# A change to a kernel

A Trainium2 kernel in Tile for eight cores. Each change is traced through the code before it is run; then its result is given, and at the end why.

## The inputs

From the reference program:

~~~python
kernel_name = 'mk_cond_resid_d4_seqx_r4_5d671f'
~~~

The reference program's inputs, by name, type and shape, before any split over the cores:

~~~text
x: bfloat16 [128, 64, 1024]
cond_128: bfloat16 [128, 128]
fside_S_0: bfloat16 [64]
L0_cond_weight: bfloat16 [64, 16, 9]
L0_cond_c_weight: bfloat16 [64, 128]
L1_cond_W0: bfloat16 [128, 128]
L1_cond_b0: bfloat16 [128]
L1_cond_W1: bfloat16 [128, 128]
L1_cond_b1: bfloat16 [128]
L1_cond_W2: bfloat16 [128, 8]
L1_cond_b2: bfloat16 [8]
L1_cond_weight: bfloat16 [8, 64, 64, 1]
L1_cond_bias_k: bfloat16 [8, 64]
L2_cond_W0: bfloat16 [128, 128]
L2_cond_b0: bfloat16 [128]
L2_cond_W1: bfloat16 [128, 128]
L2_cond_b1: bfloat16 [128]
L2_cond_W2: bfloat16 [128, 8]
L2_cond_b2: bfloat16 [8]
L2_cond_weight: bfloat16 [8, 64, 64, 1]
L2_cond_bias_k: bfloat16 [8, 64]
L3_cond_W0: bfloat16 [128, 128]
L3_cond_b0: bfloat16 [128]
L3_cond_W1: bfloat16 [128, 128]
L3_cond_b1: bfloat16 [128]
L3_cond_W2: bfloat16 [128, 8]
L3_cond_b2: bfloat16 [8]
L3_cond_weight: bfloat16 [8, 64, 64, 1]
L3_cond_bias_k: bfloat16 [8, 64]
~~~

## The kernel

This version passes the check below.

~~~python
import ml_dtypes
import numpy as np
import concourse.bass as bass
from concourse import libnrt, mybir
from concourse.libnrt import PhysicalAddress
BF = mybir.dt.bfloat16
F32 = mybir.dt.float32
ACTF = mybir.ActivationFunctionType
ALU = mybir.AluOpType
AX = mybir.AxisListType
ENG = mybir.EngineType
L = 1024
NP = 8
NS = 16
R8 = ("core_a", "core_b", "hbm")
def input_shard_spec():
    return {"x": (R8, None, None), "cond_128": (R8, None)}
C_ID, C_ME, C_MH, C_SEL, C_END = 0, 128, 136, 152, 256
def _consts():
    p = np.arange(128)
    t = np.zeros((128, C_END))
    t[:, C_ID : C_ID + 128] = np.eye(128)
    t[:, C_ME : C_ME + 8] = p[:, None] // 16 == np.arange(8)[None, :]
    t[:, C_MH : C_MH + 16] = p[:, None] % 16 == np.arange(16)[None, :]
    t[:, C_SEL : C_SEL + 48] = p[:, None] == np.arange(48)[None, :] // 16
    return t.astype(ml_dtypes.bfloat16)
def _bc(ap, dims):
    return bass.AP(ap.tensor, ap.offset, [list(ap.ap[0])] + [list(d) for d in dims])
def kernel(tc, ins, outs):
    nc = tc.nc
    table = nc.inline_tensor(_consts(), name="ktable")
    with (
        tc.tile_pool(name="sb", bufs=1) as sb,
        tc.tile_pool(name="ps", bufs=1, space=bass.MemoryType.PSUM) as ps,
        tc.manual_schedule(engines={ENG.PE, ENG.Activation, ENG.DVE, ENG.SP, ENG.Pool}),
    ):
        _body(tc, nc, ins, outs[0], table, sb, ps)
def _body(tc, nc, ins, out, table, sb, ps):
    x = ins["x"]
    W = lambda l, n: ins["L%d_cond_%s" % (l + 1, n)]
    cores = list(range(8))
    S, A, G, V = nc.sync, nc.scalar, nc.gpsimd, nc.vector
    mm = nc.tensor.matmul
    cst = sb.tile([128, C_END], BF, name="cst")
    cond = sb.tile([16, 128], BF, name="cond")
    w0 = sb.tile([128, 3, 128], BF, name="w0")
    w1 = sb.tile([128, 3, 128], BF, name="w1")
    w2 = sb.tile([128, 3, 8], BF, name="w2")
    brow = sb.tile([128, 264], BF, name="brow")
    fcol = sb.tile([64, 1], BF, name="fcol")
    cw = sb.tile([64, 16, 9], BF, name="cw")
    ccw = sb.tile([64, 128], BF, name="ccw")
    wn = sb.tile([64, 8, 64], BF, name="wn")
    w23 = sb.tile([128, 2, 256], BF, name="w23")
    bkx = sb.tile([128, 3, 64], BF, name="bkx")
    xs = [sb.tile([128, L + 8], BF, name="xs%d" % p) for p in range(NP)]
    xd = lambda p: x[2 * p : 2 * p + 2].rearrange("s c l -> (s c) l")
    h1p = sb.tile([128, 3, 48], BF, name="h1p")
    ee = sb.tile([128, 8, 16], BF, name="ee")
    dg = sb.tile([128, 48], BF, name="dg")
    dummy = sb.tile([1, 1], F32, name="dummy")
    zero = sb.tile([128, 128], BF, name="zero")
    V.memset(zero[:], 0.0)
    V.memset(dummy[:], 0.0)
    V.memset(brow[:], 0.0)
    V.memset(bkx[:], 0.0)
    V.memset(h1p[:], 0.0)
    V.memset(ee[:], 0.0)
    V.memset(dg[:], 0.0)
    for p in range(NP):
        if p < NP - 1:
            V.memset(xs[p][:, 0:4], 0.0)
        V.memset(xs[p][:, L + 4 : L + 8], 0.0)
    A.activation(dummy[:], dummy[:], ACTF.Gelu)
    def lb(eng, l, which):
        c0, c1 = {"b0": (0, 128), "b1": (128, 256), "b2": (256, 264)}[which]
        eng.dma_start(out=brow[l : l + 1, c0:c1], in_=W(l, which)[:].unsqueeze(0))
    def lw(eng, l, which):
        t = {"W0": w0, "W1": w1, "W2": w2}[which]
        eng.dma_start(out=t[:, l, :], in_=W(l, which)[:, :])
    def lbk(eng, l):
        t = bkx[:, l]
        dst = bass.AP(t.tensor, t.offset, [[t.ap[0][0] * 16, 8], [1, 64]])
        eng.dma_start(out=dst, in_=W(l, "bias_k")[:, :])
    def lx(eng, p):
        eng.dma_start(out=xs[p][:, 4 : L + 4], in_=xd(p))
    S.dma_start(out=cond[:], in_=ins["cond_128"][:, :])
    S.dma_start(out=cst[:], in_=table[:, :])
    G.dma_start(out=cw[:], in_=ins["L0_cond_weight"][:, :, :])
    for l in range(3):
        lw(S, l, "W0")
        lb(G, l, "b0")
    lw(S, 0, "W1")
    lw(S, 1, "W1")
    lx(S, 0)
    lw(S, 2, "W1")
    lb(S, 2, "b1")
    lb(G, 0, "b1")
    lb(G, 1, "b1")
    lb(G, 0, "b2")
    lw(S, 0, "W2")
    lw(S, 1, "W2")
    lw(G, 2, "W2")
    lb(S, 2, "b2")
    lb(G, 1, "b2")
    S.dma_start(out=wn[:], in_=W(0, "weight")[:, :, :, 0].rearrange("k o i -> o k i"))
    for l in (1, 2):
        S.dma_start(out=w23[:, l - 1], in_=W(l, "weight")[:, :, :, 0].rearrange("k (h l) i -> (k h) (l i)", h=16))
    G.dma_start(out=ccw[:], in_=ins["L0_cond_c_weight"][:, :])
    lbk(G, 0)
    lx(G, 1)
    lbk(G, 1)
    lbk(S, 2)
    fs = ins["fside_S_0"][:]
    G.dma_start(out=fcol[:], in_=bass.AP(fs.tensor, fs.offset, [[1, 64], [1, 1]]))
    for p in range(2, NP - 1):
        lx(S, p)
    ident = cst[:, C_ID : C_ID + 128]
    sel = cst[:, C_SEL : C_SEL + 48]
    def bank(tag):
        return ps.tile([128, 512], F32, tag=tag, name=tag, bufs={"f": 4, "cv": 3, "m": 1}[tag])
    pd = bank("cv")
    def warm(n, cols=512):
        for _ in range(n):
            mm(pd[:, 0:cols], lhsT=zero[:], rhs=_bc(zero[:], [[0, cols // 128], [1, 128]]), start=True, stop=True)
    cT = sb.tile([128, NS], BF, name="cT")
    h0 = sb.tile([128, 48], BF, name="h0")
    warm(5)
    pc = bank("f")
    mm(pc[:, 0:16], lhsT=cond[:], rhs=cst[0:16, C_ID : C_ID + 16], start=True, stop=True)
    V.tensor_copy(cT[:], pc[:, 0:16])
    warm(1)
    ex = sb.tile([64, 9, 2, 64], BF, name="ex")
    wc = sb.tile([128, 9, 64], BF, name="wc")
    cwv = cw[:]
    for k0, k1 in ((0, 5), (5, 9)):
        V.tensor_tensor(
            ex[:, k0:k1, 0].rearrange("p k (g c) -> p k g c", g=4),
            bass.AP(cwv.tensor, cwv.offset + k0, [list(cwv.ap[0]), [1, k1 - k0], [0, 4], [9, 16]]),
            _bc(cst[0:64, C_ME : C_ME + 4], [[0, k1 - k0], [1, 4], [0, 16]]),
            op=ALU.mult,
        )
    V.tensor_tensor(ex[:, 4, 0], ex[:, 4, 0], cst[0:64, C_ID : C_ID + 64], op=ALU.add)
    V.tensor_copy(ex[:, :, 1], ex[:, :, 0])
    def mlp(w, src, b, fill):
        ph = bank("f")
        for l in range(3):
            mm(ph[:, 16 * l : 16 * l + 16], lhsT=w[:, l, :], rhs=src(l), start=l == 0, stop=False, skip_group_check=True)
            fill(l)
        mm(ph[:, 0:48], lhsT=b, rhs=sel, start=False, stop=True, skip_group_check=True)
        return ph
    ph = mlp(w0, lambda l: cT[:], brow[:, 0:128], lambda l: warm(1, (512, 384, 128)[l]))
    A.activation(h0[:], ph[:, 0:48], ACTF.Gelu)
    for k0, k1 in ((0, 5), (5, 9)):
        pt = bank("cv")
        for k in range(k0, k1):
            mm(
                pt[:, 64 * (k - k0) : 64 * (k - k0) + 64],
                lhsT=ex[:, k].rearrange("p d c -> p (d c)"),
                rhs=cst[0:64, C_ID : C_ID + 64],
                start=True,
                stop=True,
            )
        n = k1 - k0
        V.tensor_copy(wc[:, k0:k1], pt[:, 0 : 64 * n].rearrange("p (k o) -> p k o", k=n))
    ys = [sb.tile([128, 512], BF, name="ys%d" % n) for n in range(NS)]
    res = [sb.tile([128, L], BF, name="res%d" % p) for p in range(NP)]
    cvb = {}
    cp = lambda eng: A.copy if eng is A else V.tensor_copy
    def conv(p, k0, k1):
        if k0 == 0:
            cvb[p] = [bank("cv"), bank("cv")]
        for k in range(k0, k1):
            for s, j in ((0, 0), (1, 1), (0, 1), (1, 0)):
                h = slice(64 * s, 64 * s + 64)
                mm(
                    cvb[p][s][64 * j : 64 * j + 64, :],
                    lhsT=wc[h, k, :],
                    rhs=xs[p][h, 512 * j + k : 512 * j + k + 512],
                    start=k == 0,
                    stop=k == 8,
                )
    def cevac(p, s, eng):
        cp(eng)(ys[2 * p + s][:], cvb[p][s][:])
    ph1 = mlp(w1, lambda l: h0[:, 16 * l : 16 * l + 16], brow[:, 128:256], lambda l: None)
    A.activation(_bc(h1p[:], [[64, 3], [1, 16]]), ph1[:, 0:48].rearrange("p (l n) -> p l n", l=3), ACTF.Gelu)
    conv(0, 0, 4)
    pl = bank("f")
    for l in (0, 1, 2):
        mm(pl[0:48, 0:8], lhsT=h1p[:, l, :], rhs=w2[:, l, :], start=l == 0, stop=False)
    mm(pl[0:48, 0:8], lhsT=sel, rhs=brow[:, 256:264], start=False, stop=True)
    conv(0, 4, 8)
    nmax = sb.tile([48, 1], F32, name="nmax")
    ssum = sb.tile([48, 1], F32, name="ssum")
    rsum = sb.tile([48, 1], F32, name="rsum")
    V.tensor_reduce(nmax[:], pl[0:48, 0:8], axis=AX.X, op=ALU.max, negate=True)
    A.activation(ee[0:48], _bc(pl[0:48, 0:8], [[1, 8], [0, 16]]), ACTF.Exp, bias=nmax[:], accum_out=ssum[:])
    wt = sb.tile([128, 4, 64], BF, name="wt")
    wnv = wn[:]
    pt = bank("f")
    for lo in range(4):
        mm(
            pt[:, 64 * lo : 64 * lo + 64],
            lhsT=bass.AP(wnv.tensor, wnv.offset + lo, [list(wnv.ap[0]), [4, 128]]),
            rhs=cst[0:64, C_ID : C_ID + 64],
            start=True,
            stop=True,
        )
    A.copy(wt[:].rearrange("p a o -> p (a o)"), pt[:, 0:256])
    V.reciprocal(rsum[:], ssum[:])
    V.tensor_scalar(dg[0:48, :], cst[0:48, C_ID : C_ID + 48], rsum[:], 16.0, op0=ALU.mult, op1=ALU.mult)
    pa = bank("f")
    mm(pa[:, 0:48], lhsT=ee[:].rearrange("p k h -> p (k h)"), rhs=dg[:], start=True, stop=True)
    conv(0, 8, 9)
    pas = sb.tile([128, 48], BF, name="pas")
    b1 = sb.tile([64, NS, 64], BF, name="b1")
    b2t = sb.tile([64, NS, 64], BF, name="b2t")
    b3t = sb.tile([64, NS, 64], BF, name="b3t")
    pr = sb.tile([64, NS, 64], BF, name="pr")
    mb = sb.tile([128, NS, 64], BF, name="mb")
    bm = sb.tile([64, 2, NS], BF, name="bm")
    ob = sb.tile([128, NP], F32, name="ob")
    ccT = sb.tile([128, 64], BF, name="ccT")
    cb = sb.tile([64, NS], BF, name="cb")
    pm = bank("m")
    class Chain:
        def __init__(self, n0, c, raw1=False):
            self.raw1 = raw1
            self.n0, self.c, self.w = n0, c, 64 * c
            self.att = sb.tile([128, 3, 16, c], BF, name="att%d" % n0)
        def attg(self, src, l0=0, l1=3):
            n0, c, nl = self.n0, self.c, l1 - l0
            V.tensor_tensor(
                self.att[:, l0:l1],
                _bc(cst[:, C_MH : C_MH + 16], [[0, nl], [1, 16], [0, c]]),
                _bc(src[:, 16 * l0 + n0 : 16 * l0 + n0 + 1], [[16, nl], [0, 16], [1, c]]),
                op=ALU.mult,
            )
        def place(self, l):
            return getattr(self, "MAB"[l])
        def agg(self, *ls, seed=True):
            for l in ls:
                t = bank("f")
                setattr(self, "MAB"[l], t)
                if seed:
                    mm(
                        t[0:64, 0 : self.w],
                        lhsT=ident[:, 0:64],
                        rhs=_bc(cst[:, C_ID : C_ID + 1], [[1, 4], [4, 16], [0, self.c]]),
                        start=True,
                        stop=False,
                        skip_group_check=True,
                    )
            g = 16 * self.c
            for l in ls:
                for lo in range(4):
                    mm(
                        self.place(l)[0:64, g * lo : g * lo + g],
                        lhsT=w23[:, l - 1, 64 * lo : 64 * lo + 64] if l else wt[:, lo, :],
                        rhs=self.att[:, l].rearrange("p h n -> p (h n)"),
                        start=not seed,
                        stop=not seed or lo == 3,
                        skip_group_check=True,
                    )
        def aevac(self, l, eng, add=False):
            dst = {0: b1, 1: b2t, 2: b3t}[l][:, self.n0 : self.n0 + self.c, :].rearrange("p n (h l) -> p n h l", h=16)
            src = _bc(self.place(l)[0:64, 0:1], [[1, self.c], [self.c, 16], [16 * self.c, 4]])
            if not add:
                cp(eng)(dst, src)
            else:
                V.tensor_tensor(dst, src, _bc(cst[0:64, C_ID : C_ID + 1], [[0, self.c], [4, 16], [1, 4]]), op=ALU.add)
        def qmm(self):
            for i in range(self.c):
                n, o = self.n0 + i, self.w + 64 * i
                d = self.A[0:64, o : o + 64]
                mm(d, lhsT=b2t[:, n, :], rhs=b1[:, n, :], start=True, stop=not self.raw1, skip_group_check=True)
                if self.raw1:
                    mm(d, lhsT=b2t[:, n, :], rhs=cst[0:64, C_ID : C_ID + 64], start=False, stop=True, skip_group_check=True)
        def qevac(self, eng):
            cp(eng)(
                pr[:, self.n0 : self.n0 + self.c, :],
                self.A[0:64, self.w : 2 * self.w].rearrange("p (n o) -> p n o", n=self.c),
            )
        def mmm(self):
            for i in range(self.c):
                n, o = self.n0 + i, self.w + 64 * i
                for d in range(2):
                    mm(self.M[64 * d : 64 * d + 64, o : o + 64], lhsT=pr[:, n, :], rhs=b3t[:, n, :], start=True, stop=True, skip_group_check=True)
        def mevac(self, eng):
            cp(eng)(
                mb[:, self.n0 : self.n0 + self.c, :],
                self.M[:, self.w : 2 * self.w].rearrange("p (n o) -> p n o", n=self.c),
            )
        def bias2(self):
            a, b = self.n0, self.n0 + self.c
            mm(pm[0:64, 112 + a : 112 + b], lhsT=bkx[:, 1, :], rhs=pas[:, 16 + a : 16 + b], start=True, stop=False, skip_group_check=True)
            for n in range(a, b):
                mm(pm[0:64, 112 + n : 113 + n], lhsT=b2t[:, n, :], rhs=bm[:, 0, n : n + 1], start=False, stop=True, skip_group_check=True)
        def b2evac(self, eng):
            cp(eng)(bm[:, 1, self.n0 : self.n0 + self.c], pm[0:64, 112 + self.n0 : 112 + self.n0 + self.c])
        def bias3(self):
            c = self.c // 2
            o = 128 + self.n0
            for s in range(2):
                v = pas[:, 32 + self.n0 + s : 32 + self.n0 + s + 1]
                mm(pm[64 * s : 64 * s + 64, o : o + c], lhsT=bkx[:, 2, :], rhs=_bc(v, [[2, c]]), start=True, stop=False, skip_group_check=True)
            self._cols(b3t, bm[:, 1], False)
        def bias1(self):
            self._cols(mb, cb, True)
        def _cols(self, st, v, stop):
            o = 128 + self.n0
            for i in range(self.c):
                n, s = self.n0 + i, i % 2
                d = pm[64 * s : 64 * s + 64, o + i // 2 : o + i // 2 + 1]
                mm(d, lhsT=st[0:64, n, :], rhs=v[:, n : n + 1], start=False, stop=stop, skip_group_check=True)
        def bevac(self, eng):
            c = self.c // 2
            cp(eng)(ob[:, self.n0 // 2 : self.n0 // 2 + c], pm[:, 128 + self.n0 : 128 + self.n0 + c])
    fb = {}
    def final(p):
        fb[p] = [bank("f"), bank("f")]
        for j in range(2):
            for s in range(2):
                h = slice(64 * j, 64 * j + 64)
                n = 2 * p + s
                mm(fb[p][j][64 * s : 64 * s + 64, :], lhsT=mb[h, n, :], rhs=ys[n][h, :], start=True, stop=True)
    def fevac(p, j, eng, a=0, b=512):
        dst, src = res[p][:, 512 * j + a : 512 * j + b], fb[p][j][:, a:b]
        if eng is A:
            A.activation(dst, src, ACTF.Identity, bias=ob[:, p : p + 1])
        else:
            V.tensor_scalar(dst, src, ob[:, p : p + 1], None, op0=ALU.add)
    c0, c1, c2 = Chain(0, 2, raw1=True), Chain(2, 2), Chain(4, 4)
    c0.attg(pa, 0, 2)
    c0.attg(pa, 2, 3)
    V.tensor_copy(pas[:], pa[:, 0:48])
    mm(pm[:, 0:64], lhsT=ccw[:], rhs=cst[0:64, C_ID : C_ID + 64], start=True, stop=True)
    V.tensor_copy(ccT[:], pm[:, 0:64])
    c0.agg(1, 0, seed=False)
    c0.aevac(1, V, add=True)
    c0.aevac(0, A)
    mm(pm[0:64, 64:80], lhsT=ccT[:], rhs=cT[:], start=True, stop=True)
    mm(pm[0:64, 96:112], lhsT=bkx[:, 0, :], rhs=pas[:, 0:16], start=True, stop=True)
    c0.agg(2, seed=False)
    V.tensor_copy(bm[:, 0], pm[0:64, 96:112])
    c0.aevac(2, V, add=True)
    cevac(0, 0, A)
    cevac(0, 1, A)
    c0.qmm()
    c0.bias2()
    c0.qevac(V)
    c0.b2evac(V)
    V.tensor_tensor(cb[:], pm[0:64, 64:80], _bc(fcol[:], [[0, 16]]), op=ALU.add)
    conv(1, 0, 1)
    c0.mmm()
    c0.mevac(V)
    c1.attg(pas)
    c0.bias3()
    conv(1, 1, 2)
    c0.bias1()
    final(0)
    c0.bevac(V)
    fevac(0, 0, V, 0, 256)
    V.memset(xs[NP - 1][:, 0:8], 0.0)
    lx(S, NP - 1)
    fevac(0, 1, A, 0, 256)
    fevac(0, 0, V, 256, 512)
    fevac(0, 1, A, 256, 512)
    c1.agg(1, 0)
    c1.aevac(1, V)
    c1.aevac(0, A)
    conv(1, 2, 5)
    c1.qmm()
    c1.bias2()
    c1.agg(2)
    c1.qevac(V)
    c1.b2evac(V)
    c1.aevac(2, A)
    conv(1, 5, 8)
    c1.mmm()
    c1.mevac(V)
    c2.attg(pas)
    c1.bias3()
    conv(1, 8, 9)
    c1.bias1()
    cevac(1, 0, A)
    cevac(1, 1, V)
    c1.bevac(V)
    c2.agg(1, 0)
    c2.aevac(1, V)
    c2.aevac(0, A)
    final(1)
    fevac(1, 0, V)
    fevac(1, 1, A)
    conv(2, 0, 3)
    c2.qmm()
    c2.bias2()
    c2.agg(2)
    c2.qevac(V)
    c2.b2evac(V)
    c2.aevac(2, A)
    conv(2, 3, 6)
    c2.mmm()
    c2.mevac(V)
    c2.bias3()
    conv(2, 6, 9)
    c2.bias1()
    cevac(2, 0, A)
    cevac(2, 1, V)
    c2.bevac(V)
    chains = {4: (8, 4), 6: (12, 4)}
    for p in range(3, NP):
        c = Chain(*chains[p]) if p in chains else None
        if c:
            c.attg(pas)
        conv(p, 0, 3)
        final(p - 1)
        fevac(p - 1, 0, V)
        fevac(p - 1, 1, A)
        if c:
            c.agg(1, 0)
            c.aevac(1, V)
            c.aevac(0, A)
        conv(p, 3, 5)
        if c:
            c.qmm()
            c.bias2()
            c.agg(2)
            c.qevac(V)
            c.b2evac(V)
            c.aevac(2, A)
        conv(p, 5, 7)
        if c:
            c.mmm()
            c.mevac(V)
            c.bias3()
        conv(p, 7, 9)
        if c:
            c.bias1()
            c.bevac(V)
        cevac(p, 0, A)
        cevac(p, 1, V)
    final(NP - 1)
    fevac(NP - 1, 0, V)
    fevac(NP - 1, 1, A)
    land = [sb.tile([128, 7, L], BF, name="land%d" % p) for p in range(NP)]
    ov = out.rearrange("(r p s) c l -> p (s c) r l", r=8, p=NP)
    near, far = (1, 4), (4, 8)
    chunks = [(p, a, a + 256) for p in range(4) for a in (0, 512, 256, 768)] + [(p, 0, L) for p in range(4, NP)]
    with tc.collective(replica_groups=[cores], shared_outs=[t[:] for t in land], sems=2 * len(chunks)) as cc:
        for arm in tc.SwitchCoreId([ENG.Pool, ENG.SP], n=128):
            rank = arm.logical % 8
            base = arm.logical - rank
            phys = [libnrt.logical_to_physical_core_id(base + r, arm.node_id_4, trn_type="TRN2") for r in range(8)]
            masks = [libnrt.get_dma_mask_from_physical(phys[r], phys[0]) for r in range(8)]
            root = PhysicalAddress.from_phys(phys[0], node_id=arm.node_id_4)
            if rank:
                for i, (p, a, b) in enumerate(chunks):
                    cc.remote_dma(
                        land[p][:, rank - 1, a:b],
                        res[p][:, a:b],
                        remote_sem=cc.sems[2 * i + (rank >= 4)],
                        pid=root.pnc,
                        routing_id=root.rid,
                        dma_engine_mask=masks[rank],
                    )
            else:
                cc.wait_entry_barrier(synchronizes=[t[:] for t in land])
                def own(p, a=0, b=L):
                    nc.sync.dma_start(out=ov[p, :, 0, a:b], in_=res[p][:, a:b])
                def remote(i, side):
                    p, a, b = chunks[i]
                    r0, r1 = side
                    n = sum(bin(masks[r]).count("1") for r in range(r0, r1))
                    v = land[p][:, r0 - 1 : r1 - 1, a:b]
                    cc.wait_inc(cc.sems[2 * i + (side is far)], n, acquire=[v])
                    nc.sync.dma_start(out=ov[p, :, r0:r1, a:b], in_=v)
                own(0)
                for i, side in ((0, near), (0, far), (1, near), (1, far), (2, near), (3, near), (2, far), (3, far)):
                    remote(i, side)
                for i in range(4, len(chunks)):
                    if chunks[i][1] == 0:
                        own(chunks[i][0])
                    remote(i, near)
                    remote(i, far)
~~~

## The check

Each version is built for the chip and then run in the instruction-level simulator with its race detector on. The run must end, and the outputs must be finite and agree with the reference within bounds. A version can fail by a data race, a semaphore race, a deadlock, NaN or inf, wrong values, a read of memory that it has not written, or a refusal by the build. The simulator fills memory that was never written with NaN and refuses most reads of bytes that still belong to an earlier tile. Tile gives a tile its slot at its first write; tiles of one tag take their slots in the order in which the code first writes them, while other ready work may be reordered; a deadlock over slots is found when the kernel is built.

## Change 1, to the kernel above

~~~diff
--- before.py
+++ after.py
@@ -358,14 +358,30 @@
     c0.bias3()
     conv(1, 1, 2)
     c0.bias1()
-    final(0)
+    fb[0] = [bank("f"), bank("f")]
+    for b in range(2):
+        for j in range(2):
+            for s in range(2):
+                h = slice(64 * j, 64 * j + 64)
+                mm(
+                    fb[0][b][64 * s : 64 * s + 64, 256 * j : 256 * j + 256],
+                    lhsT=mb[h, s, :],
+                    rhs=ys[s][h, :].rearrange("p (i b c) -> p i b c", b=2, c=128)[:, :, b],
+                    start=True,
+                    stop=True,
+                    skip_group_check=True,
+                )
     c0.bevac(V)
-    fevac(0, 0, V, 0, 256)
-    V.memset(xs[NP - 1][:, 0:8], 0.0)
-    lx(S, NP - 1)
-    fevac(0, 1, A, 0, 256)
-    fevac(0, 0, V, 256, 512)
-    fevac(0, 1, A, 256, 512)
+    for i in range(4):
+        for b, eng in ((0, V), (1, A)):
+            dst, src = res[0][:, 256 * i + 128 * b : 256 * i + 128 * b + 128], fb[0][b][:, 128 * i : 128 * i + 128]
+            if eng is A:
+                A.activation(dst, src, ACTF.Identity, bias=ob[:, 0:1])
+            else:
+                V.tensor_scalar(dst, src, ob[:, 0:1], None, op0=ALU.add)
+        if i == 0:
+            V.memset(xs[NP - 1][:, 0:8], 0.0)
+            lx(S, NP - 1)
     c1.agg(1, 0)
     c1.aevac(1, V)
     c1.aevac(0, A)
@@ -446,7 +462,8 @@
     land = [sb.tile([128, 7, L], BF, name="land%d" % p) for p in range(NP)]
     ov = out.rearrange("(r p s) c l -> p (s c) r l", r=8, p=NP)
     near, far = (1, 4), (4, 8)
-    chunks = [(p, a, a + 256) for p in range(4) for a in (0, 512, 256, 768)] + [(p, 0, L) for p in range(4, NP)]
+    chunks = [(0, a, a + 256) for a in (0, 256, 512, 768)]
+    chunks += [(p, a, a + 256) for p in range(1, 4) for a in (0, 512, 256, 768)] + [(p, 0, L) for p in range(4, NP)]
     with tc.collective(replica_groups=[cores], shared_outs=[t[:] for t in land], sems=2 * len(chunks)) as cc:
         for arm in tc.SwitchCoreId([ENG.Pool, ENG.SP], n=128):
             rank = arm.logical % 8
~~~

### Trace

1. Hunks in order.
 - Hunk 1a replaces `final(0)`. `fb[0]` still takes two "f" banks, but eight matmuls of 256 columns replace four of 512, and the bank index is now `b`, not `j`.
 - Hunk 1b replaces four evacuations of 256 columns with eight of 128. V reads bank `fb[0][0]` and A reads `fb[0][1]`, both writing `res[0]`. The memset of `xs[7][:, 0:8]` and `lx(S, 7)` move after the pair with i == 0.
 - Hunk 2 reorders the first four entries of `chunks` to columns 0, 256, 512, 768. It touches the column ranges paired with sems 2 to 5 and `land0`.

2. Indices of the new matmuls. `ys[s][h, :]` is [64, 512]. With b=2 and c=128 the view has i=2, and `[:, :, b]` leaves [64, 2, 128], which is 256 elements against an output of [64, 256].
 - Bank b, column 256*j + 128*i' + c holds source column 256*i' + 128*b + c of half j, that is output column 512*j + 256*i' + 128*b + c.
 - First: j=0, i'=0, b=0 gives bank column 0 and output column 0.
 - Middle: j=1, i'=0, b=1 gives bank column 256 and output column 640.
 - Last: j=1, i'=1, b=1 gives bank column 384 and output column 896.
 - The evacuation reads columns 128*i of bank b into `res[0]` at 256*i + 128*b. For i=2, b=1 that is bank column 256 to output column 640, and for i=3, b=1 it is 384 to 896. The mapping agrees, and the eight pieces cover all 1024 columns once.
 - `lhsT=mb[h, s, :]` equals `mb[h, n, :]` because n = 2*0 + s.

3. Are the flags safe? Every matmul has start and stop set, so nothing accumulates. The start for j=1 clears the written-bits of the bank in quadrants where j=0 wrote columns 0 to 255, but it clears bits and not data, and no later accumulating matmul uses those columns. `skip_group_check=True` is used the same way in `mmm`, with several independent starts in one bank. As values this closes.

4. Which part of the PE array does each matmul use? `lhsT=mb[h, s, :]` and the rhs both start at partition 64*j, so the row tile is 64*j. The output starts at partition 64*s, so the column tile is 64*s. In issue order for b=0:
 - j=0, s=0: row tile 0, bank fb[0][0], partitions 0-63, columns 0-255.
 - j=0, s=1: row tile 0, same bank, partitions 64-127, columns 0-255.
 - j=1, s=0: row tile 64, same bank, partitions 0-63, columns 256-511.
 - j=1, s=1: row tile 64, same bank, partitions 64-127, columns 256-511.
 The first and third write one bank in quadrants 0 and 1 from different row tiles; the second and fourth do so in quadrants 2 and 3. For b=1 the same happens in `fb[0][1]`.

5. Does anything keep the first and third apart? Both are on the tensor queue and no instruction of another engine sits between them.
 - The Trainium skill's tensor engine page states that matmuls in distinct row groups run at the same time, starting about 4 ns apart. A 256-column stream takes over 100 ns even on a warm clock, so the third starts while the first still streams.
 - Matmuls starting and completing in order is therefore no protection, since their write streams overlap.
 - The Trainium skill's PSUM page says different row tiles cannot access one bank at the same time, that software must synchronise them, and that two such writes in one bank and quadrant raise the collision error.
 - Disjoint columns do not help, since the collision is by bank and quadrant. Tile gives two tensor instructions queue order only, and that does not cover different row tiles.
 - Could operands delay the third? `mb` is written for both halves by one `c0.mevac(V)`, and `ys[0]` holds both halves from one `cevac(0, 0, A)`. Once the first matmul may start, the third's operands are ready too. `ys[1]` is ready by `cevac(0, 1, A)`, needed by the second, which precedes the third. No wait falls between second and third. Even if the second were to wait for `ys[1]`, the second and third would then run together, and the second and fourth still share bank and quadrants. The suspicion stands.

6. Does the old code have this pairing anywhere? In `final`, the bank is `fb[p][j]` and the row tile is 64*j, so each row tile has its own bank. In `conv`, the bank is `cvb[p][s]` and `h` is 64*s, again one row tile per bank. `mmm`, `qmm` and `_cols` use only rows 0-63, and `agg` and the MLP use all 128 rows. So the change removes a separation that held throughout the kernel.

7. Evacuations. V reads only bank 0 and A only bank 1, so those two engines do not meet in a bank. Both wait for all matmuls on their own bank by tile dependencies. Pieces in `res[0]` are disjoint: V has 0-127, 256-383 and so on, A the others. `ob[:, 0:1]` is written by `c0.bevac(V)` just before. Operand kinds match `fevac`. These close.

8. The moved memset follows the first V piece and A piece in text and still precedes `lx(S, 7)`; columns 4 to 7 overlap, and Tile orders the two writes. `conv(7, ...)` comes much later. This closes.

9. Chunks. There are still 4 + 12 + 4 = 20 entries and 40 sems. Senders and root use the same list, so index and columns agree. In the root, indices 0 to 3 are the four pieces of p=0, `own(0)` precedes them, and from index 4 each p has one entry starting at 0, so `own` runs once each for p=1 to 7. This closes.

10. Weighing. Values, evacuation, memset and chunk order all hold. The one fault is in step 5: in both banks, row tiles 0 and 64 write the same quadrants with nothing ordering them. It appears on every schedule, since nothing orders the matmuls of the two row tiles in a bank. The forecast is a PSUM bank conflict, reported as a data race.

Verdict before the run: it fails with a data race (chance of passing: 6 in 100).

### Result

The version failed with a data race.

~~~text
concourse.bass_interp.WorkerRaceCondition: Worker process crashed during simulation: 1 (exit code 1), 2 (exit code 1), 3 (exit code 1), 4 (exit code 1), 5 (exit code 1), 6 (exit code 1), 7 (exit code 1), 8 (exit code 1)
Worker 1 raised bass_rust.PsumBankConflict: PSUM bank conflict (core 0): PE WRITE(f_389) and the earlier PE WRITE(f_389) both use PSUM bank 6, partitions 0-31, and nothing orders them: the earlier instruction is PE instruction #226 and engine PE is only synchronized with PE instructions through #204. PSUM collision: two Tensor Engine matmuls from different row tiles (stationary operands at SBUF partitions 0 and 64, tiling mode 64x64) write the same PSUM bank quadrant (partitions 0-63 and 0-63) without ordering. The PE array runs different row tiles of one tiling mode concurrently; on trn2 this [cut]
Prior Instruction I-391 :  PE Matmult out=[dt.float32@f_389_set:[[512, 64], [1, 256]]] in=[dt.bfloat16@ys0_226_set:[[512, 64], [256, 2], [1, 128]], dt.bfloat16@mb_320_set:[[1024, 64], [1, 64]]] start_tensor_calc=True stop_tensor_calc=True tile_size=(64, 64) tile_position=(0, 0) ldweights=False  layer=timed_kernel
Current Instruction I-393 :  PE Matmult out=[dt.float32@f_389_set+256:[[512, 64], [1, 256]]] in=[dt.bfloat16@ys0_226_set+32768:[[512, 64], [256, 2], [1, 128]], dt.bfloat16@mb_320_set+65536:[[1024, 64], [1, 64]]] start_tensor_calc=True stop_tensor_calc=True tile_size=(64, 64) tile_position=(64, 0) ldweights=False  layer=timed_kernel
Prior Instruction Traceback:
File "kernel.py", line 37, in kernel
_body(tc, nc, ins, outs[0], table, sb, ps)
File "kernel.py", line 366, in _body
mm(
~~~

## Trying a fix

Steps 4 and 5 found it: I-391 (j=0, s=0, row tile 0) and I-393 (j=1, s=0, row tile 64) both write `f_389`, bank 6, unordered. The same slip sits in `fb[0][1]` and at s=1. Each (b, j) pair needs its own bank; tag "f" has four.

~~~diff
--- before.py
+++ after.py
@@ -359,5 +359,5 @@
     conv(1, 1, 2)
     c0.bias1()
-    fb[0] = [bank("f"), bank("f")]
+    fb[0] = [[bank("f") for j in range(2)] for b in range(2)]
     for b in range(2):
         for j in range(2):
@@ -365,5 +365,5 @@
                 h = slice(64 * j, 64 * j + 64)
                 mm(
-                    fb[0][b][64 * s : 64 * s + 64, 256 * j : 256 * j + 256],
+                    fb[0][b][j][64 * s : 64 * s + 64, 0:256],
                     lhsT=mb[h, s, :],
                     rhs=ys[s][h, :].rearrange("p (i b c) -> p i b c", b=2, c=128)[:, :, b],
@@ -375,5 +375,5 @@
     for i in range(4):
         for b, eng in ((0, V), (1, A)):
-            dst, src = res[0][:, 256 * i + 128 * b : 256 * i + 128 * b + 128], fb[0][b][:, 128 * i : 128 * i + 128]
+            dst, src = res[0][:, 256 * i + 128 * b : 256 * i + 128 * b + 128], fb[0][b][i // 2][:, 128 * (i % 2) : 128 * (i % 2) + 128]
             if eng is A:
                 A.activation(dst, src, ACTF.Identity, bias=ob[:, 0:1])
~~~

Each bank now sees one row tile, and its two writes lie in different quadrants. V and A still read separate banks. The new risk is that all four "f" slots are held at once, but `pa` and the three banks of `c0` have their last reads earlier, and `c1.agg` comes after all eight evacuations, so no cycle arises. PSUM stays at 4 + 3 + 1 = 8 banks. A fault in the reordered sends, hidden until now, is the remaining doubt. Chance of passing: 90 in 100.

The patched version passed the check.

The run confirms that four banks, one per (b, j) pair, remove the conflict, and that the reordered sends hide no second fault in the simulator; the patched version was not run on a chip. The patch cures the fault and adds no order between the row tiles. The try says that each (b, j) pair needs its own bank; the collision alone needs only one bank per j, as in the old `final`, and the split by b serves to keep the reads of V and A in separate banks. It gives up an overlap: all four "f" slots are taken, so the two banks of `c1.agg(1, 0)` must wait for evacuations of `fb[0]`.

## Why change 1 failed

The deciding rule is on the Trainium skill's PSUM page: different row tiles must not write one bank and quadrant at the same time, and software must order them. Before the change, `fb[p][j]` in `final` gave each row tile its own bank.

A chip would be harmed (not run): that page gives error 1004 as measured for such writes at 4 or more fp32 columns, and these have 256.

The trace in hindsight. The forecast was right, by the right cause. Step 5 decided it, from the row tiles worked out in step 4, and step 6 rightly named the protection in the old `final`. Recounted: 256 / 2.4 is about 107 ns against 4 ns between starts; i=2, b=1 lands at 640 and i=3, b=1 at 896; 4 + 12 + 4 = 20 chunks and 40 sems. The result settles the question whether anything orders the first and third matmuls. The columns taken from `ys`, the columns written in `res[0]`, the moved memset and the chunk order stay in the patched version; only the bank and the columns within it change. No step rested on left-out lines.

To carry over. When matmuls with different stationary start partitions are regrouped into shared PSUM banks, list row tile, bank and quadrant for each; two row tiles of one tiling mode in one bank and quadrant need an ordering beyond queue order, even on disjoint columns, or else a bank each.
